# A change to a kernel

A Trainium2 kernel in Tile for eight cores. Each change is traced through the code before it is run; then its result is given, and at the end why.

## The inputs

From the reference program:

~~~python
kernel_name = 'mk_seq_postln_d1_jaxref_r4_a0f94d'
_drawn_inputs = setup_float32
def setup_float32(seed: int=0):
    np.random.seed(seed)
    _w = jnp.asarray
    def _L0_attn_setup():
        import math
        import jax, jax.numpy as jnp
        import numpy as np
        D = 256
        NH = 16
        DH = D // NH
        def _rope(q, k, base=10000.0):
            half = q.shape[-1] // 2
            freqs = jnp.arange(half, dtype=q.dtype) / half
            theta = 1.0 / base ** freqs
            t = jnp.arange(q.shape[-2], dtype=q.dtype)
            ang = t[:, None] * theta[None, :]
            cos = jnp.cos(ang)[None, None, :, :]
            sin = jnp.sin(ang)[None, None, :, :]
            def rot(x):
                x1, x2 = (x[..., :half], x[..., half:])
                return jnp.concatenate([x1 * cos - x2 * sin, x1 * sin + x2 * cos], axis=-1)
            return (rot(q), rot(k))
        key = jax.random.key(0)
        k1, k2, k3 = jax.random.split(key, 3)
        x = jax.random.normal(k1, (2, 512, D), dtype=jnp.float32)
        s = 1.0 / math.sqrt(D)
        W_qkv = jax.random.normal(k2, (D, 3 * D), dtype=jnp.float32) * s
        W_o = jax.random.normal(k3, (D, D), dtype=jnp.float32) * s
        return {'x': x, 'W_qkv': W_qkv, 'W_o': W_o}
    _L0_attn_in = _L0_attn_setup()
    def _L0_ffn_setup():
        import jax, jax.numpy as jnp
        import numpy as np
        IN_DIM = 256
        OUT_DIM = 256
        NUM_EXPERTS = 8
        TOP_K = 2
        key = jax.random.key(0)
        ks = jax.random.split(key, 5)
        s = 1.0 / np.sqrt(IN_DIM)
        x = jax.random.normal(ks[0], (4, 512, IN_DIM), dtype=jnp.float32)
        Wg = jax.random.uniform(ks[1], (IN_DIM, NUM_EXPERTS), jnp.float32, -s, s)
        bg = jnp.zeros((NUM_EXPERTS,), jnp.float32)
        We = jax.random.uniform(ks[2], (NUM_EXPERTS, OUT_DIM, IN_DIM), jnp.float32, -s, s)
        be = jax.random.uniform(ks[3], (NUM_EXPERTS, OUT_DIM), jnp.float32, -s, s)
        return {'x': x, 'Wg': Wg, 'bg': bg, 'We': We, 'be': be}
    _L0_ffn_in = _L0_ffn_setup()
    _d = {'L0_attn_x': _L0_attn_in['x'], 'L0_attn_W_qkv': _L0_attn_in['W_qkv'], 'L0_attn_W_o': _L0_attn_in['W_o'], 'L0_ffn_Wg': _L0_ffn_in['Wg'], 'L0_ffn_bg': _L0_ffn_in['bg'], 'L0_ffn_We': _L0_ffn_in['We'], 'L0_ffn_be': _L0_ffn_in['be']}
    _x0 = _d['L0_attn_x']
    _d['L0_attn_x'] = jax.random.normal(jax.random.fold_in(jax.random.key(0), 1), (16, 1024, 256), dtype=_x0.dtype)
    del _x0
    return _d
def setup_float32(seed=0):
    import zlib
    import numpy as np
    out = dict(_drawn_inputs(seed))
    spreads = {'L0_ffn_bg': (0.0, 0.1)}
    factors = {}
    for name, (base, spread) in spreads.items():
        noise = np.random.default_rng([zlib.crc32(name.encode()), seed]).standard_normal(out[name].shape)
        drawn = base * np.exp(spread * noise) if base else spread * noise
        out[name] = jnp.asarray(drawn.astype(out[name].dtype))
    for name, factor in factors.items():
        out[name] = (out[name] * factor).astype(out[name].dtype)
    return out
def setup_inputs():
    return {k: jnp.asarray(v).astype(jnp.bfloat16) for k, v in setup_float32(0).items()}
~~~

## The kernel

This version passes the check below.

~~~python
import numpy as np
import ml_dtypes
import concourse.bass as bass
import concourse.tile as tile
from concourse import mybir
from concourse.mybir import ActivationFunctionType as AF
from concourse.mybir import AluOpType as ALU
BF = mybir.dt.bfloat16
F32 = mybir.dt.float32
NB, T, D, NH, NE = 2, 1024, 256, 16, 8
NT = T // 128
ET = mybir.EngineType
ORDERED = {ET.PE, ET.DVE, ET.Activation, ET.Pool}
def input_shard_spec():
    return {"L0_attn_x": (("core_a", "core_b", "hbm"), None, None)}
def _const_table():
    p = np.arange(128)
    d = p % 16
    theta = 1.0 / (10000.0 ** ((d % 8) / 8.0))
    ang = np.arange(T)[None, :] * theta[:, None]
    cos = np.cos(ang)
    sin = np.where(d < 8, -1.0, 1.0)[:, None] * np.sin(ang)
    ident = np.eye(128)
    ix = np.zeros((128, 2, 136))
    ix[:, 0, 0:128] = ident
    ix[:, 1, 8:136] = ident
    small = np.concatenate([ident, ix.reshape(128, -1)], axis=1)
    even = ((p // 16) % 2 == 0).astype(np.float64)
    msk = np.stack([even, 1.0 - even], axis=1)
    return (
        np.concatenate([small, msk], axis=1).astype(ml_dtypes.bfloat16),
        np.concatenate([cos, sin], axis=1).astype(ml_dtypes.bfloat16),
    )
def kernel(tc, ins, outs):
    nc = tc.nc
    x_in, wqkv_in, wo_in = ins["L0_attn_x"], ins["L0_attn_W_qkv"], ins["L0_attn_W_o"]
    wg_in, bg_in, we_in, be_in = ins["L0_ffn_Wg"], ins["L0_ffn_bg"], ins["L0_ffn_We"], ins["L0_ffn_be"]
    out = outs[0]
    small_np, cs_np = _const_table()
    small_d = nc.inline_tensor(small_np, name="small_consts")
    cs_d = nc.inline_tensor(cs_np, name="rope_consts")
    PSUM = bass.MemoryType.PSUM
    with (
        tc.tile_pool(name="const", bufs=1) as cp,
        tc.tile_pool(name="work", bufs=3) as wp,
        tc.tile_pool(name="probs", bufs=22) as pp,
        tc.tile_pool(name="dram", bufs=1, space=bass.MemoryType.DRAM) as dp,
        tc.tile_pool(name="ps_s", bufs=3, space=PSUM) as ps_s,
        tc.tile_pool(name="ps_m", bufs=2, space=PSUM) as ps_m,
    ):
        wq = cp.tile([128, 2, 768], BF, name="wqkv")
        wsw = cp.tile([128, 2, 512], BF, name="wsw")
        sm = cp.tile([128, 128 + 272 + 2], BF, name="sm")
        cs = cp.tile([128, 2, T], BF, name="cs")
        wox = cp.tile([128, 2, 264], BF, name="wox")
        wo = cp.tile([128, 2, 256], BF, name="wo")
        wg = cp.tile([128, 2, NE], BF, name="wg")
        be = cp.tile([NE, D], BF, name="be")
        bgr = cp.tile([1, NE], BF, name="bgr")
        weT = cp.tile([128, 2, NE, D], BF, name="weT")
        xv = [x_in[b].rearrange("(t p) d -> p t d", p=128) for b in range(NB)]
        xs = {}
        for b, c in ((0, 0), (0, 1), (0, 2), (0, 3), (1, 0), (1, 1), (1, 2), (1, 3)):
            if c % 2 == 0:
                xt = pp.tile([128, 2, 2, D], BF, tag="p", name="x")
            xs[b, c] = xt[:, c % 2]
        we_nat = [pp.tile([128, 2, 2, D], BF, tag="p", name="we") for _ in range(4)]
        nc.sync.dma_start(out=xs[0, 0], in_=xv[0][:, 0:2, :])
        nc.scalar.dma_start(out=wq[:], in_=wqkv_in[:, :].rearrange("(k p) o -> p k o", p=128))
        nc.sync.dma_start(out=sm[:], in_=small_d[:, :])
        nc.scalar.dma_start(out=cs[:], in_=cs_d[:, :].rearrange("p (c t) -> p c t", c=2))
        for c in range(1, 4):
            nc.sync.dma_start(out=xs[0, c], in_=xv[0][:, 2 * c : 2 * c + 2, :])
        nc.sync.dma_start(out=wo[:], in_=wo_in[:, :].rearrange("(k p) o -> p k o", p=128))
        nc.sync.dma_start(out=wg[:], in_=wg_in[:, :].rearrange("(k p) e -> p k e", p=128))
        nc.sync.dma_start(out=be[:], in_=be_in[:, :])
        nc.sync.dma_start(out=bgr[:], in_=bg_in[:].unsqueeze(0))
        wev = we_in[:, :, :].rearrange("e (c p) i -> p e c i", p=128)
        for i in range(4):
            nc.sync.dma_start(out=we_nat[i][:], in_=wev[:, 2 * i : 2 * i + 2, :, :])
        for c in range(4):
            nc.sync.dma_start(out=xs[1, c], in_=xv[1][:, 2 * c : 2 * c + 2, :])
        ident = sm[:, 0:128]
        ix = sm[:, 128:400].rearrange("p (k o) -> p k o", k=2)
        mskb = sm[:, 400:402]
        msk = cp.tile([128, 2], F32, name="msk")
        neg1 = cp.tile([128, 128], BF, name="neg1")
        warm = cp.tile([128, 1], F32, name="warm")
        mhalf = cp.tile([128, 1], F32, name="mhalf")
        gs = cp.tile([128, 2, NE], F32, name="gs")
        nc.gpsimd.memset(neg1[:], -1.0)
        nc.gpsimd.memset(mhalf[:], -0.5)
        nc.vector.memset(warm[:], 0.0)
        nc.scalar.activation(warm[:], warm[:], AF.Exp)
        xT = [cp.tile([128, 2, T], BF, name=f"xT{b}") for b in range(NB)]
        qT = [cp.tile([128, 2, T], BF, name=f"qT{b}") for b in range(NB)]
        kM = [[cp.tile([128, 2, T], BF, name=f"k{m}{b}") for m in range(2)] for b in range(NB)]
        va = [cp.tile([128, NT, NH, 17], BF, name=f"va{b}") for b in range(NB)]
        for b in range(NB):
            nc.gpsimd.memset(va[b][:, :, :, 16:17], 1.0)
        rden = cp.tile([128, NB * NT, NH], F32, name="rden")
        obuf = cp.tile([128, NB * NT, D], BF, name="obuf")
        every = cp.tile([128, 8, NB * NT, D], BF, name="every")
        wv = wq[:, :, 0:512].rearrange("p k (h s d) -> p k h s d", s=2, d=8)
        sv = wsw[:].rearrange("p k (h s d) -> p k h s d", s=2, d=8)
        for k in range(2):
            nc.vector.tensor_copy(sv[:, k, :, 0, :], wv[:, k, :, 1, :])
            nc.vector.tensor_copy(sv[:, k, :, 1, :], wv[:, k, :, 0, :])
        nc.vector.tensor_copy(msk[:], mskb)
        def flush_late():
            while late:
                ent = late.pop(0)
                if advance(ent) is None:
                    posts.remove(ent)
        def mtile(shape, dtype, name):
            if longs[0] + len(late) >= 2:
                flush_late()
            return ps_m.tile(shape, dtype, tag="m", name=name)
        def rstd(dst, mv):
            nc.vector.tensor_scalar(out=dst[:], in0=mv[:, 1:2], scalar1=1e-5, scalar2=None, op0=ALU.add)
            nc.gpsimd.tensor_tensor(out=dst[:], in0=dst[:], in1=mhalf[:], op=ALU.pow)
        def qkv(b, c):
            early = b == 0 and c == 0
            sl = slice(c * 256, (c + 1) * 256)
            tp = mtile([128, 2, 256], BF, "tp")
            for i in range(2):
                for k in range(2):
                    nc.tensor.transpose(tp[:, k, i * 128 : (i + 1) * 128], xs[b, c][:, i, k * 128 : (k + 1) * 128], ident)
            if early:
                nc.scalar.copy(xT[b][:, :, sl], tp[:])
            else:
                nc.vector.tensor_copy(xT[b][:, :, sl], tp[:])
            yield 270, 1
            for g in range(2):
                for s in range(2):
                    ps = mtile([128, 2, 256], F32, "ab")
                    col = s * 256 + g * 128
                    for v, w in ((0, wq), (1, wsw)):
                        for k in range(2):
                            nc.tensor.matmul(ps[:, v, :], lhsT=w[:, k, col : col + 128], rhs=xT[b][:, k, sl], start=k == 0, stop=k == 1)
                    tt = wp.tile([128, 2, 256], BF, tag="rt", name="rt", bufs=3)
                    nc.vector.tensor_tensor(out=tt[:], in0=ps[:], in1=cs[:, :, sl], op=ALU.mult)
                    if s == 0:
                        nc.vector.tensor_tensor(out=qT[b][:, g, sl], in0=tt[:, 0, :], in1=tt[:, 1, :], op=ALU.add)
                    else:
                        kr = wp.tile([128, 256], BF, tag="kr", name="kr", bufs=3)
                        nc.vector.tensor_tensor(out=kr[:], in0=tt[:, 0, :], in1=tt[:, 1, :], op=ALU.add)
                        for m in range(2):
                            nc.vector.tensor_scalar(out=kM[b][m][:, g, sl], in0=kr[:], scalar1=msk[:, m : m + 1], scalar2=None, op0=ALU.mult)
                    yield 530, 0
            ps = mtile([128, 2, 256], F32, "vp")
            for i in range(2):
                t = 2 * c + i
                for k in range(2):
                    nc.tensor.matmul(ps[:, i, :], lhsT=xT[b][:, k, t * 128 : (t + 1) * 128], rhs=wq[:, k, 512:768], start=k == 0, stop=k == 1)
            nc.vector.tensor_copy(va[b][:, 2 * c : 2 * c + 2, :, 0:16], ps[:].rearrange("p i (h d) -> p i h d", d=16))
            yield 530, 0
        def prep():
            for e in range(NE):
                tp = mtile([128, 2, 256], BF, "wt")
                for oc in range(2):
                    for k in range(2):
                        nc.tensor.transpose(tp[:, k, oc * 128 : (oc + 1) * 128], we_nat[e // 2][:, e % 2, oc, k * 128 : (k + 1) * 128], ident)
                nc.vector.tensor_copy(weT[:, :, e, :], tp[:])
                yield 270, 0
        def prep_gate():
            woT = wp.tile([128, 2, 256], BF, name="woT", bufs=1)
            tp = mtile([128, 2, 256], BF, "wt")
            for oc in range(2):
                for k in range(2):
                    nc.tensor.transpose(tp[:, oc, k * 128 : (k + 1) * 128], wo[:, k, oc * 128 : (oc + 1) * 128], ident)
            nc.vector.tensor_copy(woT[:], tp[:])
            nc.vector.tensor_copy(wox[:, :, 0:128], wo[:, :, 0:128])
            nc.vector.tensor_copy(wox[:, :, 136:264], wo[:, :, 128:256])
            nc.vector.tensor_copy(ix[:, 0, 128:136], wg[:, 0, :])
            nc.vector.tensor_copy(ix[:, 1, 0:8], wg[:, 1, :])
            yield 270, 1
            ps = mtile([128, 2, 2, NE], F32, "gp")
            for k in range(2):
                for oc in range(2):
                    nc.tensor.matmul(ps[:, 0, k, :], lhsT=woT[:, oc, k * 128 : (k + 1) * 128], rhs=wg[:, oc, :], start=oc == 0, stop=oc == 1)
            nc.vector.tensor_copy(wox[:, :, 128:136], ps[:, 0])
            yield 110, 0
            ps = mtile([128, 2, NE], F32, "gp2")
            for k in range(2):
                nc.tensor.matmul(ps[:, 0, :], lhsT=neg1[:], rhs=wg[:, k, :], start=k == 0, stop=k == 1)
            nc.tensor.matmul(ps[:, 1, :], lhsT=neg1[0:1, :], rhs=bgr[0:1, :], start=True, stop=True)
            nc.vector.tensor_copy(gs[:], ps[:])
            yield 80, 0
        def pv_work(b, t, P):
            while longs[0]:
                yield 0, 1
            pv = mtile([128, NH, 17], F32, "pv")
            longs[0] += 1
            for hi, h in enumerate([0, 1, 2, 3, 8, 9, 10, 11, 4, 5, 6, 7, 12, 13, 14, 15]):
                g, j, par = h // 8, (h % 8) // 2, h % 2
                for kb in range(t + 1):
                    nc.tensor.matmul(pv[:, h, :], lhsT=P[kb][j // 2][:, j % 2, g * 2 + par, :], rhs=va[b][:, kb, h, :], start=kb == 0, stop=kb == t)
                if hi < NH - 1:
                    yield 18 * (t + 1), 0
            bt = b * NT + t
            nc.vector.reciprocal(rden[:, bt, :], pv[:, :, 16])
            ybf = wp.tile([128, NH, 16], BF, name="ybf")
            nc.vector.tensor_tensor(out=ybf[:], in0=pv[:, :, 0:16], in1=rden[:, bt, :].unsqueeze(2).to_broadcast([128, NH, 16]), op=ALU.mult)
            longs[0] -= 1
            posts.append([post_work(b, t, ybf), unit[0] + 1])
            yield 18 * (t + 1), 0
        def post_work(b, t, ybf):
            bt = b * NT + t
            yf = ybf[:].rearrange("p h d -> p (h d)")
            tp = mtile([128, 2, 128], BF, "yt")
            for k in range(2):
                nc.tensor.transpose(tp[:, k, :], yf[:, k * 128 : (k + 1) * 128], ident)
            yT = wp.tile([128, 2, 128], BF, name="yT")
            nc.vector.tensor_copy(yT[:], tp[:])
            yield 140, 1
            r = mtile([128, 264], F32, "r")
            tsl = slice(t * 128, (t + 1) * 128)
            for k in range(2):
                nc.tensor.matmul(r[:, k * 128 : k * 128 + 136], lhsT=xT[b][:, k, tsl], rhs=ix[:, k, :], start=k == 0, stop=False, skip_group_check=True)
            for k in range(2):
                nc.tensor.matmul(r[:], lhsT=yT[:, k, :], rhs=wox[:, k, :], start=False, stop=k == 1, skip_group_check=True)
            st = wp.tile([128, 2, 6], F32, name="st")
            mv = wp.tile([128, 2], F32, name="mv")
            rs = wp.tile([128, 1], F32, name="rs")
            nc.vector.bn_stats(st[:, 0, :], r[:, 0:128])
            nc.vector.bn_stats(st[:, 1, :], r[:, 136:264])
            nc.vector.bn_aggr(mv[:], st[:])
            rstd(rs, mv)
            lg = wp.tile([128, NE], F32, name="lg")
            nc.vector.scalar_tensor_tensor(out=lg[:], in0=gs[:, 0, :], scalar=mv[:, 0:1], in1=r[:, 128:136], op0=ALU.mult, op1=ALU.add)
            yield 420, -1
            x1 = wp.tile([128, 256], BF, name="x1")
            nc.vector.tensor_scalar(out=x1[:, 0:128], in0=r[:, 0:128], scalar1=mv[:, 0:1], scalar2=rs[:], op0=ALU.subtract, op1=ALU.mult)
            nc.vector.tensor_scalar(out=x1[:, 128:256], in0=r[:, 136:264], scalar1=mv[:, 0:1], scalar2=rs[:], op0=ALU.subtract, op1=ALU.mult)
            nc.vector.scalar_tensor_tensor(out=lg[:], in0=lg[:], scalar=rs[:], in1=gs[:, 1, :], op0=ALU.mult, op1=ALU.subtract)
            m8 = wp.tile([128, 8], F32, name="m8")
            nc.vector.max(m8[:], lg[:])
            nm = wp.tile([128, 1], F32, name="nm")
            nc.vector.tensor_scalar(out=nm[:], in0=m8[:, 0:1], scalar1=-1.0, scalar2=None, op0=ALU.mult)
            ge = wp.tile([128, NE], F32, name="ge")
            nc.scalar.activation(ge[:], lg[:], AF.Exp, bias=nm[:], scale=1.0)
            yield 0, 1
            gsum = wp.tile([128, 1], F32, name="gsum")
            gw = wp.tile([128, NE], F32, name="gw")
            nc.vector.scalar_tensor_tensor(out=gw[:], in0=lg[:], scalar=m8[:, 1:2], in1=ge[:], op0=ALU.is_ge, op1=ALU.mult, accum_out=gsum[:])
            nc.vector.reciprocal(gsum[:], gsum[:])
            gb = wp.tile([128, NE], BF, name="gb")
            nc.vector.tensor_scalar(out=gb[:], in0=gw[:], scalar1=gsum[:], scalar2=None, op0=ALU.mult)
            yield 0, 1
            x1p = mtile([128, 3, 128], BF, "x1p")
            for k in range(2):
                nc.tensor.transpose(x1p[:, k, :], x1[:, k * 128 : (k + 1) * 128], ident)
            nc.tensor.transpose(x1p[0:NE, 2, :], gb[:], ident)
            gT = wp.tile([NE, 128], BF, name="gT")
            nc.vector.tensor_copy(gT[:], x1p[0:NE, 2, :])
            x1T = wp.tile([128, 2, 128], BF, name="x1T")
            nc.vector.tensor_copy(x1T[:], x1p[:, 0:2, :])
            gd = dp.tile([NE, 128], BF, name=f"gd{bt}", tag=f"gd{bt}")
            nc.sync.dma_start(out=gd[:], in_=gT[:])
            G = wp.tile([128, NE, 128], BF, name="G")
            nc.sync.dma_start(out=G[:], in_=gd[:].unsqueeze(0).to_broadcast([128, NE, 128]))
            yield 210, 4
            xg = wp.tile([128, 2, NE, 128], BF, name="xg", bufs=2)
            nc.vector.tensor_tensor(
                out=xg[:],
                in0=x1T[:].unsqueeze(2).to_broadcast([128, 2, NE, 128]),
                in1=G[:].unsqueeze(1).to_broadcast([128, 2, NE, 128]),
                op=ALU.mult,
            )
            yield 0, 1
            finish_gen(prep_box[0])
            while longs[0]:
                yield 0, 1
            yp = mtile([128, 256], F32, "yp")
            longs[0] += 1
            nc.tensor.matmul(yp[:], lhsT=gT[:], rhs=be[:], start=True, stop=False, skip_group_check=True)
            for k in range(2):
                nc.tensor.matmul(yp[:, k * 128 : (k + 1) * 128], lhsT=x1T[:, k, :], rhs=ident, start=False, stop=False, skip_group_check=True)
            for e in range(NE):
                for k in range(2):
                    nc.tensor.matmul(yp[:], lhsT=xg[:, k, e, :], rhs=weT[:, k, e, :], start=False, stop=e == NE - 1 and k == 1, skip_group_check=True)
                if e % 2 == 1 and e < NE - 1:
                    yield 530, 0
            st2 = wp.tile([128, 6], F32, name="st2")
            mv2 = wp.tile([128, 2], F32, name="mv2")
            rs2 = wp.tile([128, 1], F32, name="rs2")
            nc.vector.bn_stats(st2[:], yp[:])
            nc.vector.bn_aggr(mv2[:], st2[:])
            rstd(rs2, mv2)
            longs[0] -= 1
            yield 530, -1
            nc.vector.tensor_scalar(out=obuf[:, bt, :], in0=yp[:], scalar1=mv2[:, 0:1], scalar2=rs2[:], op0=ALU.subtract, op1=ALU.mult)
            done_tile(bt)
            yield 0, 0
        groups = [(0, 2), (2, 4), (4, 6), (6, 8), (8, 10), (10, 12), (12, 14), (14, 15), (15, 16)]
        cc_box = []
        prep_box = []
        stores = []
        ov = out[:, :, :].rearrange("(r b) (t p) d -> p r b t d", b=NB, p=128)
        def flush_stores():
            while stores:
                lo, hi = stores.pop(0)
                for t in range(lo, hi):
                    nc.sync.dma_start(out=ov[:, :, lo // NT, t % NT, :], in_=every[:, :, t, :])
        def done_tile(bt):
            for i, (lo, hi) in enumerate(groups):
                if hi - 1 == bt:
                    cc = cc_box[0]
                    inc = cc.remote_dma_broadcast_einops(every[:, :, lo:hi, :], obuf[:, lo:hi, :], remote_sem=cc.sems[i], repeat="R p t f -> S p R t f")
                    cc.wait_inc(cc.sems[i], inc, acquire=[every[:, :, lo:hi, :]])
                    flush_stores()
                    stores.append((lo, hi))
        units = [(b, t, kb) for b in range(NB) for t in range(NT) for kb in [t] + list(range(t))]
        unit = [0]
        pvq = []
        posts = []
        chores = []
        late = []
        longs = [0]
        def advance(ent):
            try:
                cost, away = next(ent[0])
            except StopIteration:
                return None
            if away > 0:
                ent[1] = unit[0] + away
            return cost, away
        def step(budget):
            spent = 0
            for ent in list(posts[:4]):
                if spent >= budget:
                    break
                while ent[1] <= unit[0] and spent < budget:
                    res = advance(ent)
                    if res is None:
                        posts.remove(ent)
                        break
                    spent += res[0]
                    if res[1] < 0:
                        late.append(ent)
                        break
            pvs = 0
            while pvq and pvq[0][1] <= unit[0] and pvs < 700 and spent < budget:
                res = advance(pvq[0])
                if res is None:
                    pvq.pop(0)
                else:
                    pvs += res[0]
                    spent += res[0]
            while chores and spent < budget:
                ent = chores[0]
                if ent[1] > unit[0]:
                    if len(chores) < 2 or chores[1][1] > unit[0]:
                        break
                    ent = chores[1]
                res = advance(ent)
                if res is None:
                    chores.remove(ent)
                else:
                    spent += res[0]
            flush_late()
            return spent
        def finish_gen(gen):
            for _ in gen:
                pass
        with tc.collective(replica_groups=[list(range(8))], shared_outs=[every[:]], sems=len(groups)) as cc, tc.manual_schedule(engines=ORDERED):
            cc_box.append(cc)
            chunks = {(b, c): qkv(b, c) for b in range(NB) for c in range(4)}
            finish_gen(chunks[(0, 0)])
            gate = prep_gate()
            prep_box.append(prep())
            chores.extend([[g, 0] for g in [gate, chunks[(0, 1)], chunks[(0, 2)], chunks[(0, 3)], prep_box[0], chunks[(1, 0)], chunks[(1, 1)], chunks[(1, 2)], chunks[(1, 3)]]])
            Ps = {}
            for u, (b, t, kb) in enumerate(units):
                unit[0] = u
                if u == 2:
                    finish_gen(gate)
                if kb == t and t % 2 == 0:
                    finish_gen(chunks[(b, t // 2)])
                st = [ps_s.tile([128, 2, 4, 128], F32, tag="s", name="s") for _ in range(2)]
                for gi in range(4):
                    g, par = gi // 2, gi % 2
                    for j in range(4):
                        rows = slice(32 * j, 32 * j + 32)
                        nc.tensor.matmul(
                            st[j // 2][:, j % 2, gi, :],
                            lhsT=kM[b][par][rows, g, kb * 128 : (kb + 1) * 128],
                            rhs=qT[b][rows, g, t * 128 : (t + 1) * 128],
                            start=True,
                            stop=True,
                        )
                P = []
                for p in range(2):
                    pt = pp.tile([128, 2, 4, 128], BF, tag="p", name="p")
                    nc.scalar.activation(pt[:], st[p][:], AF.Exp, scale=0.25)
                    if kb == t:
                        nc.gpsimd.affine_select(out=pt[:], in_=pt[:], pattern=[[0, 8], [1, 128]], compare_op=ALU.is_ge, fill=0.0, base=0, channel_multiplier=-1)
                    P.append(pt)
                Ps.setdefault((b, t), {})[kb] = P
                if (kb == t - 1) or t == 0:
                    pvq.append([pv_work(b, t, Ps.pop((b, t))), u + (2 if t else 3)])
                step(1300)
            while posts or pvq or chores:
                unit[0] += 1
                step(1e9)
            flush_stores()
~~~

## The check

Each version is built for the chip and then run in the instruction-level simulator with its race detector on. The run must end, and the outputs must be finite and agree with the reference within bounds. A version can fail by a data race, a semaphore race, a deadlock, NaN or inf, wrong values, a read of memory that it has not written, or a refusal by the build. The simulator fills memory that was never written with NaN and refuses most reads of bytes that still belong to an earlier tile. Tile gives a tile its slot at its first write; tiles of one tag take their slots in the order in which the code first writes them, while other ready work may be reordered; a deadlock over slots is found when the kernel is built. The race detector takes semaphore waits and drains, with what follows from them, as order. Queue order serves between TensorE's matmuls and transposes, except in the row-tile case below; on another engine it does not order a compute instruction's write after an earlier compute instruction's read, whatever the distance. It also counts as data races, when nothing orders them, two engines on one PSUM bank and 32-partition quadrant, reads included; two matmuls from different row tiles of one tiling mode into one bank and quadrant; and two Pool instructions in which different Q7 cores both read or both write the same 16 partitions, the cores being counted from each operand's start partition. A wait on an engine's compute instruction covers its earlier compute instructions. Most reads of SBUF or PSUM bytes last written under another tensor's name are refused, padding included.

## Change 1, to the kernel above

~~~diff
--- before.py
+++ after.py
@@ -107,20 +107,14 @@
             nc.vector.tensor_copy(sv[:, k, :, 0, :], wv[:, k, :, 1, :])
             nc.vector.tensor_copy(sv[:, k, :, 1, :], wv[:, k, :, 0, :])
         nc.vector.tensor_copy(msk[:], mskb)
-        def flush_late():
-            while late:
-                ent = late.pop(0)
-                if advance(ent) is None:
-                    posts.remove(ent)
         def mtile(shape, dtype, name):
-            if longs[0] + len(late) >= 2:
-                flush_late()
             return ps_m.tile(shape, dtype, tag="m", name=name)
         def rstd(dst, mv):
             nc.vector.tensor_scalar(out=dst[:], in0=mv[:, 1:2], scalar1=1e-5, scalar2=None, op0=ALU.add)
             nc.gpsimd.tensor_tensor(out=dst[:], in0=dst[:], in1=mhalf[:], op=ALU.pow)
         def qkv(b, c):
             early = b == 0 and c == 0
+            addeng = nc.vector if early else nc.gpsimd
             sl = slice(c * 256, (c + 1) * 256)
             tp = mtile([128, 2, 256], BF, "tp")
             for i in range(2):
@@ -141,10 +135,10 @@
                     tt = wp.tile([128, 2, 256], BF, tag="rt", name="rt", bufs=3)
                     nc.vector.tensor_tensor(out=tt[:], in0=ps[:], in1=cs[:, :, sl], op=ALU.mult)
                     if s == 0:
-                        nc.vector.tensor_tensor(out=qT[b][:, g, sl], in0=tt[:, 0, :], in1=tt[:, 1, :], op=ALU.add)
+                        addeng.tensor_tensor(out=qT[b][:, g, sl], in0=tt[:, 0, :], in1=tt[:, 1, :], op=ALU.add)
                     else:
                         kr = wp.tile([128, 256], BF, tag="kr", name="kr", bufs=3)
-                        nc.vector.tensor_tensor(out=kr[:], in0=tt[:, 0, :], in1=tt[:, 1, :], op=ALU.add)
+                        addeng.tensor_tensor(out=kr[:], in0=tt[:, 0, :], in1=tt[:, 1, :], op=ALU.add)
                         for m in range(2):
                             nc.vector.tensor_scalar(out=kM[b][m][:, g, sl], in0=kr[:], scalar1=msk[:, m : m + 1], scalar2=None, op0=ALU.mult)
                     yield 530, 0
@@ -203,7 +197,7 @@
             ybf = wp.tile([128, NH, 16], BF, name="ybf")
             nc.vector.tensor_tensor(out=ybf[:], in0=pv[:, :, 0:16], in1=rden[:, bt, :].unsqueeze(2).to_broadcast([128, NH, 16]), op=ALU.mult)
             longs[0] -= 1
-            posts.append([post_work(b, t, ybf), unit[0] + 1])
+            posts.append([post_work(b, t, ybf), unit[0] + 1, False])
             yield 18 * (t + 1), 0
         def post_work(b, t, ybf):
             bt = b * NT + t
@@ -220,31 +214,43 @@
                 nc.tensor.matmul(r[:, k * 128 : k * 128 + 136], lhsT=xT[b][:, k, tsl], rhs=ix[:, k, :], start=k == 0, stop=False, skip_group_check=True)
             for k in range(2):
                 nc.tensor.matmul(r[:], lhsT=yT[:, k, :], rhs=wox[:, k, :], start=False, stop=k == 1, skip_group_check=True)
+            rb = wp.tile([128, 264], F32, name="rb")
+            nc.vector.tensor_copy(rb[:, 0:128], r[:, 0:128])
+            nc.vector.tensor_copy(rb[:, 128:264], r[:, 128:264])
+            yield 420, 0
             st = wp.tile([128, 2, 6], F32, name="st")
             mv = wp.tile([128, 2], F32, name="mv")
             rs = wp.tile([128, 1], F32, name="rs")
-            nc.vector.bn_stats(st[:, 0, :], r[:, 0:128])
-            nc.vector.bn_stats(st[:, 1, :], r[:, 136:264])
+            nc.vector.bn_stats(st[:, 0, :], rb[:, 0:128])
+            nc.vector.bn_stats(st[:, 1, :], rb[:, 136:264])
+            yield 0, 0
             nc.vector.bn_aggr(mv[:], st[:])
+            yield 0, 0
             rstd(rs, mv)
+            yield 0, 0
             lg = wp.tile([128, NE], F32, name="lg")
-            nc.vector.scalar_tensor_tensor(out=lg[:], in0=gs[:, 0, :], scalar=mv[:, 0:1], in1=r[:, 128:136], op0=ALU.mult, op1=ALU.add)
-            yield 420, -1
+            nc.vector.scalar_tensor_tensor(out=lg[:], in0=gs[:, 0, :], scalar=mv[:, 0:1], in1=rb[:, 128:136], op0=ALU.mult, op1=ALU.add)
+            yield 0, 1
             x1 = wp.tile([128, 256], BF, name="x1")
-            nc.vector.tensor_scalar(out=x1[:, 0:128], in0=r[:, 0:128], scalar1=mv[:, 0:1], scalar2=rs[:], op0=ALU.subtract, op1=ALU.mult)
-            nc.vector.tensor_scalar(out=x1[:, 128:256], in0=r[:, 136:264], scalar1=mv[:, 0:1], scalar2=rs[:], op0=ALU.subtract, op1=ALU.mult)
             nc.vector.scalar_tensor_tensor(out=lg[:], in0=lg[:], scalar=rs[:], in1=gs[:, 1, :], op0=ALU.mult, op1=ALU.subtract)
+            nc.vector.tensor_scalar(out=x1[:, 0:128], in0=rb[:, 0:128], scalar1=mv[:, 0:1], scalar2=rs[:], op0=ALU.subtract, op1=ALU.mult)
+            yield 0, 0
             m8 = wp.tile([128, 8], F32, name="m8")
             nc.vector.max(m8[:], lg[:])
+            nc.vector.tensor_scalar(out=x1[:, 128:256], in0=rb[:, 136:264], scalar1=mv[:, 0:1], scalar2=rs[:], op0=ALU.subtract, op1=ALU.mult)
+            yield 0, 0
             nm = wp.tile([128, 1], F32, name="nm")
             nc.vector.tensor_scalar(out=nm[:], in0=m8[:, 0:1], scalar1=-1.0, scalar2=None, op0=ALU.mult)
+            yield 0, 0
             ge = wp.tile([128, NE], F32, name="ge")
             nc.scalar.activation(ge[:], lg[:], AF.Exp, bias=nm[:], scale=1.0)
             yield 0, 1
             gsum = wp.tile([128, 1], F32, name="gsum")
             gw = wp.tile([128, NE], F32, name="gw")
             nc.vector.scalar_tensor_tensor(out=gw[:], in0=lg[:], scalar=m8[:, 1:2], in1=ge[:], op0=ALU.is_ge, op1=ALU.mult, accum_out=gsum[:])
+            yield 0, 0
             nc.vector.reciprocal(gsum[:], gsum[:])
+            yield 0, 0
             gb = wp.tile([128, NE], BF, name="gb")
             nc.vector.tensor_scalar(out=gb[:], in0=gw[:], scalar1=gsum[:], scalar2=None, op0=ALU.mult)
             yield 0, 1
@@ -261,13 +267,17 @@
             G = wp.tile([128, NE, 128], BF, name="G")
             nc.sync.dma_start(out=G[:], in_=gd[:].unsqueeze(0).to_broadcast([128, NE, 128]))
             yield 210, 4
-            xg = wp.tile([128, 2, NE, 128], BF, name="xg", bufs=2)
-            nc.vector.tensor_tensor(
-                out=xg[:],
-                in0=x1T[:].unsqueeze(2).to_broadcast([128, 2, NE, 128]),
-                in1=G[:].unsqueeze(1).to_broadcast([128, 2, NE, 128]),
-                op=ALU.mult,
-            )
+            xg = wp.tile([128, NE, 2, 128], BF, name="xg", bufs=2)
+            def scale(i):
+                nc.vector.tensor_tensor(
+                    out=xg[:, 2 * i : 2 * i + 2],
+                    in0=x1T[:].unsqueeze(1).to_broadcast([128, 2, 2, 128]),
+                    in1=G[:, 2 * i : 2 * i + 2, :].unsqueeze(2).to_broadcast([128, 2, 2, 128]),
+                    op=ALU.mult,
+                )
+            scale(0)
+            yield 0, 0
+            scale(1)
             yield 0, 1
             finish_gen(prep_box[0])
             while longs[0]:
@@ -279,18 +289,25 @@
                 nc.tensor.matmul(yp[:, k * 128 : (k + 1) * 128], lhsT=x1T[:, k, :], rhs=ident, start=False, stop=False, skip_group_check=True)
             for e in range(NE):
                 for k in range(2):
-                    nc.tensor.matmul(yp[:], lhsT=xg[:, k, e, :], rhs=weT[:, k, e, :], start=False, stop=e == NE - 1 and k == 1, skip_group_check=True)
+                    nc.tensor.matmul(yp[:], lhsT=xg[:, e, k, :], rhs=weT[:, k, e, :], start=False, stop=e == NE - 1 and k == 1, skip_group_check=True)
                 if e % 2 == 1 and e < NE - 1:
+                    if e < 5:
+                        scale(e // 2 + 2)
                     yield 530, 0
+            ac = wp.tile([128, 256], F32, name="ac")
+            nc.vector.tensor_copy(ac[:], yp[:])
+            longs[0] -= 1
+            yield 530, 0
             st2 = wp.tile([128, 6], F32, name="st2")
             mv2 = wp.tile([128, 2], F32, name="mv2")
             rs2 = wp.tile([128, 1], F32, name="rs2")
-            nc.vector.bn_stats(st2[:], yp[:])
+            nc.vector.bn_stats(st2[:], ac[:])
+            yield 0, 0
             nc.vector.bn_aggr(mv2[:], st2[:])
+            yield 0, 0
             rstd(rs2, mv2)
-            longs[0] -= 1
-            yield 530, -1
-            nc.vector.tensor_scalar(out=obuf[:, bt, :], in0=yp[:], scalar1=mv2[:, 0:1], scalar2=rs2[:], op0=ALU.subtract, op1=ALU.mult)
+            yield 0, 1
+            nc.vector.tensor_scalar(out=obuf[:, bt, :], in0=ac[:], scalar1=mv2[:, 0:1], scalar2=rs2[:], op0=ALU.subtract, op1=ALU.mult)
             done_tile(bt)
             yield 0, 0
         groups = [(0, 2), (2, 4), (4, 6), (6, 8), (8, 10), (10, 12), (12, 14), (14, 15), (15, 16)]
@@ -314,9 +331,9 @@
         units = [(b, t, kb) for b in range(NB) for t in range(NT) for kb in [t] + list(range(t))]
         unit = [0]
         pvq = []
+        selects = []
         posts = []
         chores = []
-        late = []
         longs = [0]
         def advance(ent):
             try:
@@ -328,38 +345,41 @@
             return cost, away
         def step(budget):
             spent = 0
-            for ent in list(posts[:4]):
-                if spent >= budget:
-                    break
-                while ent[1] <= unit[0] and spent < budget:
-                    res = advance(ent)
+            pvs = 0
+            moved = True
+            while moved:
+                moved = False
+                for ent in list(posts[:4]):
+                    if ent[1] <= unit[0]:
+                        if spent >= budget and ent[2]:
+                            continue
+                        res = advance(ent)
+                        moved = True
+                        if res is None:
+                            posts.remove(ent)
+                        else:
+                            spent += res[0]
+                for _ in range(4):
+                    if not (pvq and pvq[0][1] <= unit[0] and pvs < 700 and spent < budget):
+                        break
+                    res = advance(pvq[0])
+                    moved = True
                     if res is None:
-                        posts.remove(ent)
-                        break
-                    spent += res[0]
-                    if res[1] < 0:
-                        late.append(ent)
-                        break
-            pvs = 0
-            while pvq and pvq[0][1] <= unit[0] and pvs < 700 and spent < budget:
-                res = advance(pvq[0])
-                if res is None:
-                    pvq.pop(0)
-                else:
-                    pvs += res[0]
-                    spent += res[0]
-            while chores and spent < budget:
-                ent = chores[0]
-                if ent[1] > unit[0]:
-                    if len(chores) < 2 or chores[1][1] > unit[0]:
-                        break
-                    ent = chores[1]
-                res = advance(ent)
-                if res is None:
-                    chores.remove(ent)
-                else:
-                    spent += res[0]
-            flush_late()
+                        pvq.pop(0)
+                    else:
+                        pvs += res[0]
+                        spent += res[0]
+                if chores and spent < budget:
+                    ent = chores[0]
+                    if ent[1] > unit[0] and len(chores) > 1:
+                        ent = chores[1]
+                    if ent[1] <= unit[0]:
+                        res = advance(ent)
+                        moved = True
+                        if res is None:
+                            chores.remove(ent)
+                        else:
+                            spent += res[0]
             return spent
         def finish_gen(gen):
             for _ in gen:
@@ -395,12 +415,16 @@
                     pt = pp.tile([128, 2, 4, 128], BF, tag="p", name="p")
                     nc.scalar.activation(pt[:], st[p][:], AF.Exp, scale=0.25)
                     if kb == t:
-                        nc.gpsimd.affine_select(out=pt[:], in_=pt[:], pattern=[[0, 8], [1, 128]], compare_op=ALU.is_ge, fill=0.0, base=0, channel_multiplier=-1)
+                        selects.append(pt)
                     P.append(pt)
                 Ps.setdefault((b, t), {})[kb] = P
                 if (kb == t - 1) or t == 0:
                     pvq.append([pv_work(b, t, Ps.pop((b, t))), u + (2 if t else 3)])
                 step(1300)
+                for _ in range(2 if t < 2 else 1):
+                    if selects:
+                        pt = selects.pop(0)
+                        nc.gpsimd.affine_select(out=pt[:], in_=pt[:], pattern=[[0, 8], [1, 128]], compare_op=ALU.is_ge, fill=0.0, base=0, channel_multiplier=-1)
             while posts or pvq or chores:
                 unit[0] += 1
                 step(1e9)
~~~

### Trace

1. The hunks in order.
 - `flush_late` and the `late` list go; `mtile` becomes a plain allocation from tag "m" (2 slots, one PSUM bank each).
 - `addeng`: RoPE adds outside chunk (0,0) move to Pool; operands `tt`, `qT`, `kr` in SBUF.
 - Post entries gain a third field, `False`.
 - `post_work`: `r` is copied to new F32 tile `rb` [128,264]; statistics, `lg` and `x1` read `rb`; many `yield 0, 0`.
 - `xg` becomes [128, NE, 2, 128], still `bufs=2`, written by four `scale(i)` calls: two before `yp`, two inside its loop.
 - `yp` is copied to new `ac`; statistics and `obuf` read that.
 - `step` is rewritten as passes: one advance per post in `posts[:4]`, up to four pv advances, one chore.
 - `affine_select` is queued in `selects` and issued after `step`.

2. Space and operands. `rb` adds 3 × 1056 bytes and `ac` 3 × 1024 bytes per partition, about 6 KiB. The main tiles are roughly: `every` 64 KiB, probs 22 × 2 KiB, `xT`/`qT` 16, `kM` 16, `weT` 8, `va` 8.5, `obuf` 8, G 6, xg 8, and consts under 15. The total is under 200 KiB, short of 208. Pool adds touch SBUF only, which the Trainium skill (PSUM page) requires of that engine. `rb[:, 0:128]` and `rb[:, 128:264]` cover every later read. Closed.

3. Selects. For t < 2 both pops come in the diagonal unit; for t ≥ 2 one comes in that unit and one in the next. The reader `pv_work` is ready at `u + 2` or `u + 3`, with u the last unit of t. For t = 2 (units 3, 4, 5) selects are traced at 3 and 4, and the reader starts at 7 or later. Closed by the `pvq.append` line.

4. PSUM slots of tag "m". Can a second long holder block? `pv` and `yp` both wait on `while longs[0]`, and `r`, `tp`, `x1p` are read out before the next yield. At most one long plus one short tile is open, against two slots. Closed.

5. Probs slots (22). t = 7 of b = 0 makes 16 tiles in units 28 to 35; its pv is ready at 37. Heads cost 144 and `pvs < 700` gives 5 per step, so at unit 38 units 28..38 hold 22 tiles. The x tiles must be free by then: chores total about 23000, and a step-by-step count of the spare budget puts the first step of chunk (1,3) at step 17. Step 38 reaches head 10, so the first eight heads, which read all of `P[kb][0]`, are done before unit 39. Fits exactly.

6. Posts timeline in the new code. `spent >= budget and ent[2]` never holds, since `ent[2]` is `False`, so a ready post always advances. With start unit s: `yt` at s, `r` at s+1, `ge` at s+2, `gb` at s+3, `x1p`/`gT`/`x1T`/`G` at s+4 (`yield 210, 4`), `scale(0)` and `scale(1)` at s+8, `yp` at s+9 if `longs[0]` is 0.

7. Question: do `x1T` (3 slots) and `xg` (2 slots) suffice when posts crowd? A tile of t = 6 starts near 33. The crowding is at the change of batch. pv of (0,7): steps 37, 38, 39 give 15 heads, and step 40 the last, so that post has s = 41.
 Step 40 then has `pvs` 144. pv (1,0), ready at 36+3 = 39, costs 16 × 18 = 288 and finishes too (432): s = 41. pv (1,1), ready at 40, does 8 heads of 36.
 Step 41 finishes pv (1,1): s = 42.
 pv (1,2), units 39..41, is ready at 43: 13 heads of 54 in step 43, 3 in step 44, so s = 45.
 The post of (0,6) is gone in step 43, so `posts[:4]` holds (0,7), (1,0), (1,1), (1,2).

8. `x1T` is written at 45, 45, 46 and, for (1,2), at 49. Post (0,7) writes `xg` at 49 and starts `yp` at 50. In step 49, pass 1 traces on VectorE: `scale(0)` of (0,7), `scale(0)` of (1,0), then for (1,2) `nc.vector.tensor_copy(gT[:], ...)` and `nc.vector.tensor_copy(x1T[:], ...)`. Pass 2 traces `scale(1)` of (0,7).
 The fourth `x1T` needs the slot of the first, that of (0,7). Its readers include `in0=x1T[:].unsqueeze(1)...` in `scale(1)`, `scale(2)` and `scale(3)` of (0,7), all traced after that copy.

9. Can VectorE take `scale(1)` ahead of the copy? `tc.manual_schedule(engines=ORDERED)` names `ET.DVE`, so VectorE follows the code's order, and the Trainium skill (PSUM page) gives its queue as strict FIFO. The copy waits for a release that waits for instructions behind it on the same engine. The `gT` copy just before it can still clear: `gT` of (0,7) is read by the `gd` DMA and by the first `yp` matmul, on TensorE, whose other "m" slot is free after pv (1,3) in step 48. The `x1T` copy cannot clear.

10. Does the result hang on one unit? If the post of (1,2) started at 46, its `x1T` copy would fall in pass 1 of step 50, after the first segment of `yp` of (0,7) with `scale(2)`, but before `scale(3)`, traced at e = 3 in pass 2. The cycle remains.
 `xg` gives a second one: (0,7) and (1,0) take both slots at 49. In step 50, (0,7) traces e = 0, 1 and `scale(2)`, then (1,1) traces its `scale(0)` into a third `xg`. That waits for `xg` of (0,7), whose `scale(3)` lies behind it on VectorE.
 In the earlier form the whole `xg` was one instruction traced before `yp`, so a third `xg` waited for TensorE matmuls only; splitting it across `yp` removes that freedom.

11. Was it reached earlier, in b = 0? Starts there fall near 5, 6 or 7, 10, 14, 18, 25, spaced enough: the third `x1T` is at 14 while the first `yp` runs in that step, and the fourth is at 18. No cycle before the batch change.

12. Remaining places. The Pool adds and the pow of `rstd` work on all 128 partitions from partition 0, so each Q7 core keeps its own sixteen. `flush_stores`, the groups and the collective's semaphores are unchanged, with tiles finishing in the order of the posts.

13. Weighing. The one fault is a slot cycle on VectorE at the change from b = 0 to b = 1: `x1T` first, `xg` next. It follows from program order alone, so it would be met when the kernel is built, before any value is compared. The forecast is a deadlock over slots; the residual doubt is in the hand count of steps 40 to 50, which has one unit of slack.

Verdict before the run: it deadlocks (chance of passing: 7 in 100).

### Result

The version was refused by the build.

~~~text
ValueError: Not enough space for pool "probs" with 44 kb per partition, max_allocated=0 in MemoryType.SB. There was 39.875 kb per partition left
Pool allocated at kernel.py:54
~~~

## Trying a fix

"probs" asks for 22 × 2 KiB = 44 KiB; 39.875 remain. Recounted with 32-byte padding, "const" takes 137536 bytes (`every` 65536) and "work" 34464, leaving the message's 40832. The change added `rb` (3 × 1056) and `ac` (3 × 1024); without these 6240 bytes the pool fitted. Step 2's rough total missed this. A repair must free 4224 bytes and keep all 22 probs slots. Two slots for `rb`, `ac`, `G` and `x1T` free 1056 + 1024 + 2048 + 512 = 4640. With at most two open posts two slots suffice, so `posts[:4]` becomes `posts[:2]`. That also mends the cycles of steps 9 and 10, where `x1T` or `xg` waits for a later `scale`. More slots there would cost missing space.

~~~diff
--- before.py
+++ after.py
@@ -215,5 +215,5 @@
             for k in range(2):
                 nc.tensor.matmul(r[:], lhsT=yT[:, k, :], rhs=wox[:, k, :], start=False, stop=k == 1, skip_group_check=True)
-            rb = wp.tile([128, 264], F32, name="rb")
+            rb = wp.tile([128, 264], F32, name="rb", bufs=2)
             nc.vector.tensor_copy(rb[:, 0:128], r[:, 0:128])
             nc.vector.tensor_copy(rb[:, 128:264], r[:, 128:264])
@@ -261,9 +261,9 @@
             gT = wp.tile([NE, 128], BF, name="gT")
             nc.vector.tensor_copy(gT[:], x1p[0:NE, 2, :])
-            x1T = wp.tile([128, 2, 128], BF, name="x1T")
+            x1T = wp.tile([128, 2, 128], BF, name="x1T", bufs=2)
             nc.vector.tensor_copy(x1T[:], x1p[:, 0:2, :])
             gd = dp.tile([NE, 128], BF, name=f"gd{bt}", tag=f"gd{bt}")
             nc.sync.dma_start(out=gd[:], in_=gT[:])
-            G = wp.tile([128, NE, 128], BF, name="G")
+            G = wp.tile([128, NE, 128], BF, name="G", bufs=2)
             nc.sync.dma_start(out=G[:], in_=gd[:].unsqueeze(0).to_broadcast([128, NE, 128]))
             yield 210, 4
@@ -295,5 +295,5 @@
                         scale(e // 2 + 2)
                     yield 530, 0
-            ac = wp.tile([128, 256], F32, name="ac")
+            ac = wp.tile([128, 256], F32, name="ac", bufs=2)
             nc.vector.tensor_copy(ac[:], yp[:])
             longs[0] -= 1
@@ -350,5 +350,5 @@
             while moved:
                 moved = False
-                for ent in list(posts[:4]):
+                for ent in list(posts[:2]):
                     if ent[1] <= unit[0]:
                         if spent >= budget and ent[2]:
~~~

The pool should find 45472 bytes for 45056. A third post starts only after an earlier one is wholly traced, so no two-slot tag waits for later code. The new risk is timing: delayed posts hold `ybf`, and their `yp` can delay a pv. Counted, `yp` of (0,5) is at 36, just before pv (0,7) at 37, and (1,6) moves to 66, filling exactly 22 probs slots at 67. It fits without slack, so a pass is likely, not certain. Chance of passing: 80 in 100.

The patched version passed the check.

The run confirms that the patched pools fit and that no slot cycle remains; the patched version was not run on a chip. The patch cures the space fault. It gives up the overlap of a third and fourth open post, and the third slot of `G` and `x1T`. Neither the cycles of steps 9 and 10 nor the counts of the forecast are proven.

## Why change 1 failed

The deciding rule, that the pools together must fit one SBUF partition, comes from the message. The Trainium skill (SBUF page) puts the usable space at about 208 KiB. Before the change the same probs pool fitted with 2,016 bytes to spare, and the re-laid `xg` keeps its size, so that margin alone protected the `probs` line.

On a chip. The build refuses this version, so no program exists and nothing reaches a chip.

The trace in hindsight. Step 2 went wrong. It wrote "The total is under 200 KiB, short of 208" from rounded figures. Its listed items, with the consts at 15 KiB and the 6 KiB of growth, come to about 199.5 KiB, but it left out the rest of the work pool: `rt`, `kr`, `woT`, `ybf`, `yT`, `x1`, `gT`, `x1T` and the small statistics tiles, 13,888 bytes in all. With the 32-byte padding all the tiles together need 217,056 bytes, which is 4,064 above 208 KiB. The space that the message reports is 160 bytes less than 208 KiB would leave, which makes the shortfall 4,224. The printed shapes, dtypes and `bufs` counts were enough for this sum before the run.

Step 13 therefore called the slot cycle "the one fault" and forecast a deadlock. It put the residual doubt in the hand count of steps 40 to 50 alone, although the space sum of step 2 was the unsound one. The failing version stopped for lack of space, so no message confirms or denies that cycle. The patched version does not have it as described: with two posts open at most, an earlier post is wholly traced before a third writes its `x1T` or `xg`.

To carry over. When a change adds work tiles to a kernel whose pools nearly fill SBUF, add up every tag in bytes, times its `bufs`, before closing the space question. A list of only the main tiles can omit more than the remaining margin.
